# A change to a kernel

A Trainium2 kernel in raw Bass. Each change is traced through the code before it is run; then its result is given, and at the end why.

## The inputs

The reference program's inputs, by name, type and shape:

~~~text
x: float32 [8, 128, 256]
fside_S2_0: float32 [128]
ctx_2048: float32 [8, 128, 256]
L0_attn_W_q: float32 [256, 256]
L0_attn_W_kv: float32 [256, 256]
L0_attn_W_o: float32 [256, 256]
L0_xattn_k: float32 [16, 256]
L0_ffn_W1: float32 [8, 256, 512]
L0_ffn_b1: float32 [8, 512]
L0_ffn_W2: float32 [8, 512, 512]
L0_ffn_b2: float32 [8, 512]
L0_ffn_W3: float32 [8, 512, 256]
L0_ffn_b3: float32 [8, 256]
L0_ffn_Wg: float32 [256, 8]
L0_ffn_bg: float32 [8]
L1_attn_Wqa: float32 [256, 192]
L1_attn_Wqb: float32 [192, 2048]
L1_attn_Wkva: float32 [256, 128]
L1_attn_Wkvb: float32 [64, 3072]
L1_attn_Wo: float32 [2048, 256]
L1_xattn_wq: float32 [256, 256]
L1_xattn_bq: float32 [256]
L1_xattn_wkv: float32 [512, 256]
L1_xattn_bkv: float32 [512]
L1_xattn_wp: float32 [256, 256]
L1_xattn_bp: float32 [256]
L1_ffn_w_gate: float32 [1024, 256]
L1_ffn_w_up: float32 [1024, 256]
L1_ffn_w_down: float32 [256, 1024]
~~~

## The kernel

This version passes the check below. Parts that the changes do not touch are left out, as marked.

~~~python
from contextlib import ExitStack
import numpy as np
import concourse.bass as bass
from concourse import mybir
P = 128
NT = 8
D = 256
DC = D // P
NE = 8
FH = 512
FC = FH // P
CH = 8
# ... lines 13 to 16 left out
H4 = 16
QL = 192
S4 = float(np.float32(P) ** np.float32(-0.5))
SLOTS = 2 * P
PAIRS = NT
SINGLES = NE - 1
ET = PAIRS + SINGLES
ROWS = PAIRS * SLOTS + SINGLES * P
TILE = [j // 2 + PAIRS * (j % 2) for j in range(ET)]
# ... lines 26 to 33 left out
F16 = mybir.dt.float16
# ... lines 35 to 38 left out
def shape_constants():
# ... lines 40 to 47 left out
    for h in range(16):
        for k in range(8):
            s = slice(16 * h, 16 * h + 16)
# ... lines 51 to 69 left out
    parts["before"] = np.tile(np.tril(np.ones((NE, NE))).reshape(1, -1), (P, 1))
# ... lines 71 to 75 left out
    return np.concatenate(list(parts.values()), 1).astype(np.float32), at
CONST_AT = shape_constants()[1]
def decoder_kernel(nc, a, out):
    with ExitStack() as ctx:
        named = {}
        def sem(name):
            if name not in named:
                named[name] = ctx.enter_context(nc.semaphore(name))
            return named[name]
        def sb(name, shape, dt=F32, scope=ctx):
            return scope.enter_context(nc.sbuf_tensor(name, shape, dt))
        bank = [ctx.enter_context(nc.psum_tensor(f"bank{k}", [P, 512], F32)) for k in range(8)]
        ncol = max(hi for _, hi in CONST_AT.values())
        nlate = min(CONST_AT[name][0] for name in EARLY)
        const = sb("const", [P, nlate])
        cst = {name: const[:, lo:hi] for name, (lo, hi) in CONST_AT.items() if name not in EARLY}
        x = sb("x", [P, NT, D])
# ... lines 93 to 105 stand in the diff
        st = sb("st", [P, NT, 6])
        mv = sb("mv", [P, NT, 2])
# ... lines 108 to 121 left out
        sb3 = ExitStack()
        b3 = sb("b3", [NE, D], F32, sb3)
        sb3.close()
        bv5 = sb("bv5", [P, D], F32)
        swg = ExitStack()
        wg = sb("wg", [P, DC, NE], F32, swg)
        swg.close()
# ... lines 129 to 154 left out
        sx = ExitStack()
        xn = sb("xn", [P, NT, D], F32, sx)
        xnT = sb("xnT", [P, DC, NT, P], F32, sx)
        sx.close()
        sx = ExitStack()
        sb("xn_place", [P, NT, D], F32, sx)
        combT = sb("combT", [NE, NT, P], F32, sx)
        sx.close()
        sx = ExitStack()
        xg = sb("xg", [P, 2, 2, D], F32, sx)
        xgT = sb("xgT", [P, 2, 2, DC, SLOTS], F16, sx)
        yb = sb("yb", [P, 2, 2, D], F32, sx)
        hf = sb("hf", [P, 2, 2 * SLOTS], F32, sx)
        sx.close()
        sb("row_place", [P, 2, NT, D])
        s3 = ExitStack()
        WE = 2 * 2 * FH + FC * D + 2 * FH
        wraw = sb("wraw", [P, 2, WE // 2], F32, s3)
        s3e = ExitStack()
        early = sb("early", [P, NE // 2, 2, WE], F16, s3e)
        const12 = sb("const12", [P, ncol - nlate], F32, s3e)
        cst.update({name: const12[:, lo - nlate:hi - nlate] for name, (lo, hi) in CONST_AT.items() if name in EARLY})
        s1, s2 = ExitStack(), ExitStack()
# ... lines 178 to 193 left out
        s1.close()
# ... lines 195 to 201 left out
        wvT = sb("wvT", [P, H4, 64], F32, s2)
        wo4b = sb("wo4b", [P, H4 // 2, D], F32, s2)
        s2.close()
        s3e.close()
        wsp = sb("wsp", [P, NE, 2, WE], F16, s3)
        h1 = sb("h1", [P, 2, FC, SLOTS], F16, s3)
        h2 = sb("h2", [P, 2, FC, SLOTS], F16, s3)
        s4w = ExitStack()
        wqa = sb("wqa", [P, DC, 2 * P], F32, s4w)
        wkva = sb("wkva", [P, DC, P], F32, s4w)
        s4w.close()
# ... lines 213 to 219 stand in the diff
        ew = sb("ew", [P, 2, DC, D], F32)
        kx2 = sb("kx2", [P, DC, NT, 2, P], F32)
        vpad = sb("vpad", [P, NT, H4, 32], F32)
        bkm = sb("bkm", [P, DC, 2], F32)
        bq5 = sb("bq5", [P, DC], F32)
        bp5 = sb("bp5", [P, D], F32)
        eqf = sb("eqf", [P, 4, D], F32)
# ... lines 227 to 234 stand in the diff
        rk = sb("rk", [P, 2, 64], F32, s4)
        rq = sb("rq", [P, 2, 2, 4, 64], F32, s4)
        qs = sb("qs", [P, 2, H4, P], F32, s4)
        qT = sb("qT", [P, 2, H4, P], F32, s4)
        sm = sb("sm", [P, 2, H4, P], F32, s4)
        nm = sb("nm", [P, 2, H4], F32, s4)
        rsum = sb("rsum", [P, 2, H4], F32, s4)
        rinv = sb("rinv", [P, 2, H4], F32, s4)
        sy = ExitStack()
# ... lines 244 to 250 stand in the diff
        xiT = sb("xiT", [P, DC, NT, P], BF16, s56)
        fw = sb("fw", [P, 3, 2048], F32, s56)
# ... lines 253 to 262 left out
        i5 = sb("i5", [P, 2, H4], F32, s5)
# ... lines 264 to 269 left out
        s5.close()
        s6 = ExitStack()
# ... lines 272 to 277 left out
        fhT = sb("fhT", [P, 2, 8, P], BF16, s6)
# ... lines 279 to 284 stand in the diff
        W2 = slice(2048, 4096)
# ... lines 286 to 298 left out
        def prep4_moves():
            yield wab[:, 0].rearrange("p h n -> p (h n)"), bank[5][:]
            yield wab[:, 1].rearrange("p h n -> p (h n)"), bank[6][:]
# ... lines 302 to 308 stand in the diff
        block = ctx.enter_context(nc.Block())
        @block.sync
        def _(sp):
# ... lines 312 to 342 left out
            for i, name in enumerate(("L0_ffn_b1", "L0_ffn_b2")):
                sp.dma_start(b12[32 * i:32 * i + 32, :], a[name].rearrange("e (c p) -> (e c) p", p=P)).then_inc(sem("gate_loaded"), 16)
            for e in range(NE):
# ... lines 346 to 350 left out
                if e == 2:
# ... lines 352 to 354 left out
                    sp.dma_start(wo4b[:], a["L1_attn_Wo"][P * H4 // 2:].rearrange("(h v) n -> v h n", v=P)).then_inc(sem("w4p_loaded"), 16)
                    sp.wait_ge(sem("skip_added"), 4)
                    sp.dma_start(wo4a[:], a["L1_attn_Wo"][0:P * H4 // 2].rearrange("(h v) n -> v h n", v=P)).then_inc(sem("w4p_loaded"), 16)
# ... lines 358 to 367 left out
            sp.wait_ge(sem("prep4_psum"), 8)
# ... lines 369 to 380 stand in the diff
                    sp.wait_ge(sem("xgT_psum"), j + 1)
                    rows_in(j + 2)
                rows_out(j)
            sp.wait_ge(sem("l3_psum"), ET)
            sp.wait_ge(sem(f"gathered{NT // 2 - 1}"), 16 * 4)
            for i, name in enumerate(("L1_xattn_wq", "L1_xattn_wp")):
# ... lines 387 to 391 left out
            for i, (name, c) in enumerate((("L1_ffn_w_gate", 8), ("L1_ffn_w_up", 8), ("L1_ffn_w_down", 2))):
# ... lines 393 to 398 left out
        def _(pool):
# ... lines 400 to 402 left out
            def split_low(k):
                e, half = k // 2, k % 2
                cols = slice(2048 * half, 2048 * half + 2048)
                if k < POOL_HALVES:
                    pool.wait_ge(sem("w_hi_pool"), k + 1)
                else:
                    pool.wait_ge(sem("w_hi"), k - POOL_HALVES + 1)
                for q in range(QUARTERS):
                    part = slice(cols.start + 512 * q, cols.start + 512 * q + 512)
                    last = nc.gpsimd.tensor_tensor(wsp[:, e, 1, part], wraw[:, half, 512 * q:512 * q + 512], wsp[:, e, 0, part], ALU.subtract)
                last.then_inc(sem("w_split"), 1)
            for k in range(POOL_HALVES):
                pool.wait_ge(sem("w_loaded_odd" if k % 2 else "w_loaded_even"), (16 if k % 2 else 32) * (k // 2 + 1))
                for q in range(QUARTERS):
                    part = slice(2048 * (k % 2) + 512 * q, 2048 * (k % 2) + 512 * q + 512)
                    last = nc.gpsimd.tensor_copy(wsp[:, k // 2, 0, part], wraw[:, k % 2, 512 * q:512 * q + 512])
# ... lines 419 to 421 left out
            for lo, hi in ((0, 12), (12, ROWS // P)):
                pool.dma_start(xs[P * lo:P * hi, :].rearrange("(b p) d -> p b d", p=P), zeros[:, 0:hi - lo]).then_inc(sem("zero_filled"), 16)
# ... lines 424 to 426 left out
            for h in range(HG):
                if h >= 2:
                    pool.wait_ge(sem("conv_psum"), 2 * (h - 1))
                for c in range(DC):
                    g = slice(CH * h, CH * h + CH)
# ... lines 432 to 439 left out
            pool.wait_ge(sem("route_ready"), 4)
# ... lines 441 to 446 stand in the diff
                for r in range(2):
# ... lines 448 to 460 left out
            def divide(i, j):
                u, hs = j // 4, slice(4 * (j % 4), 4 * (j % 4) + 4)
# ... lines 463 to 465 left out
            def pair4(i, after):
                for j in range(8):
                    if after is not None and j >= 1:
                        rope_q(after, (j - 1) // 4, (j - 1) % 4)
                    if j >= 2:
                        divide(i, j - 2)
                if after is not None:
                    rope_q(after, 1, 3)
# ... lines 474 to 488 left out
        def _(act):
            def preload(function):
                nc.scalar.activation(unread[:], cst["ident"][0:1, 0:1], function)
            def deviation(n, lo=0, hi=NT):
                act.wait_ge(sem("ln_var"), n)
                if n < 4:
                    nc.scalar.activation(sd[:, lo:hi], ve[:, lo:hi], ACT.Sqrt).then_inc(sem("ln_sd"), 1)
                else:
                    nc.scalar.activation(sd[:, lo:hi], ve[:, lo:hi], ACT.Ln).then_inc(sem("ln_log"), 1)
                    act.wait_ge(sem("ln_log"), n - 3)
                    nc.scalar.activation(rs[:].rearrange("p t k -> p k t")[:, 0, lo:hi], sd[:, lo:hi], ACT.Exp, scale=-0.5).then_inc(sem("ln_sd"), 1)
            def xnT_copies(s):
                for half in range(2):
                    act.wait_ge(sem("xnT_psum"), 4 * (s - 1) + 2 * half + 1)
                    nc.scalar.copy(xnT[:, 0, 4 * half:4 * half + 4, :].rearrange("p t s -> p (t s)"), bank[2 * half][:]).then_inc(sem("xnT_act"), 1)
            def split_high(k):
                e, half = k // 2, k % 2
                act.wait_ge(sem("w_loaded_odd" if half else "w_loaded_even"), (16 if half else 32) * (e + 1))
                nc.scalar.copy(wsp[:, e, 0, 2048 * half:2048 * half + 2048], wraw[:, half, :]).then_inc(sem("w_hi"), 1)
            deviation(1)
            act.wait_ge(sem("prep1_psum"), 1)
            nc.scalar.copy(woT[:].rearrange("p c n -> p (c n)"), bank[4][:]).then_inc(sem("prep1_ready"), 1)
            for c in range(DC):
                act.wait_ge(sem("prep1_psum"), c + 2)
                nc.scalar.copy(toF[:, c, :], bank[5 + c][:]).then_inc(sem("prep1_ready"), 1)
            xnT_copies(1)
            def norms(half):
                act.wait_ge(sem("ss_done"), 4 * half + 4)
                cols = slice(P * half, P * half + P)
                nc.scalar.activation(sn[:, cols], ss[:, cols], ACT.Sqrt).then_inc(sem("norm_ready"), 1)
            for t in range(NT):
# ... lines 520 to 523 left out
                nc.scalar.copy(qk[:, t, :], bank[t % 4][:]).then_inc(sem("qk_ready"), 1)
# ... lines 525 to 527 left out
            nc.scalar.copy(toO[:, 0:2, :].rearrange("p c n -> p (c n)"), bank[7][:]).then_inc(sem("prep1_ready"), 1)
            act.wait_ge(sem("prep1_psum"), 5)
            nc.scalar.copy(toO[:, 2, :], bank[4][:, 0:D]).then_inc(sem("prep1_ready"), 1)
            nc.scalar.copy(identb[:], cst["ident"]).then_inc(sem("prep1_ready"), 1)
            norms(1)
            for t in range(NT):
# ... lines 534 to 536 left out
                nc.scalar.copy(kqT[:, t % 4, :], bank[4 + t % 4][:]).then_inc(sem("kqT_ready"), 1)
# ... lines 538 to 544 left out
            nc.scalar.copy(bT[:], bank[4][:, 0:64]).then_inc(sem("gate_act"), 1)
# ... lines 546 to 554 left out
            for k in range(2):
                act.wait_ge(sem("gate_psum"), k + 4)
                nc.scalar.copy(combT[:, 4 * k:4 * k + 4, :].rearrange("p t s -> p (t s)"), bank[5 + k][0:NE, :]).then_inc(sem("gate_act"), 1)
            moves4 = list(prep4_moves())
            def prep(lo, hi):
                for k in range(lo, hi):
                    act.wait_ge(sem("prep4_psum"), k + 1)
                    nc.scalar.copy(*moves4[k]).then_inc(sem("prep4_act"), 1)
# ... lines 563 to 569 left out
            act.sem_inc(sem("h1_f32"), CREDIT)
            act.sem_inc(sem("h2_f32"), CREDIT)
            act.sem_inc(sem("y_ready"), CREDIT)
# ... lines 573 to 576 left out
            def hidden(layer, j):
                n, u = SIZES[j], j % 2
                e = act.value_load(eid[0:1, TILE[j]:TILE[j] + 1], min_val=0, max_val=NE - 1)
                nc.scalar.copy(be[:, layer - 1, u, :], bT[:, bass.ds(e * FC + 32 * (layer - 1), FC)]).then_inc(sem("bias_ready"), 1)
                act.wait_ge(sem("bias_ready"), 2 * j + layer)
                for p in range(2):
                    act.wait_ge(sem(f"l{layer}_psum"), 2 * j + p + 1)
                    act.wait_ge(sem("h2_lo" if layer == 1 else "h1_lo"), 2 * j + p + 1)
# ... lines 585 to 588 left out
            def expert_out(j):
                n, u = SIZES[j], j % 2
                act.wait_ge(sem("l3_psum"), j + 1)
                act.wait_ge(sem(f"y{u}_stored"), j // 2 * 16 + 16)
                nc.scalar.copy(yb[:, u, 0:n // P].rearrange("p b d -> p (b d)"), bank[4 + u][:, 0:D * n // P]).then_inc(sem("y_ready"), 1)
# ... lines 594 to 600 stand in the diff
                    hidden(1, j + 1)
                expert_out(j)
            nc.scalar.preload_act_table_set("natural_log_exp_and_others")
            def xnT_pair(i):
                act.wait_ge(sem("xnT_psum"), 12 + i + 1)
                nc.scalar.copy(xnT[:, :, 2 * i:2 * i + 2, :].rearrange("p c t s -> p c (t s)"),
# ... lines 607 to 619 left out
            xnT_pair(0)
            deviation(5, 2, 4)
# ... lines 622 to 629 stand in the diff
            def exps(i, u, g):
                act.wait_ge(sem("nm_ready"), i * 8 + (4 * u + g + 1))
# ... lines 632 to 634 left out
            def queries(i, j):
                u, g = j // 4, j % 4
                act.wait_ge(sem("q4_psum"), i * 8 + (j + 1))
                nc.scalar.copy(qs[:, u, 4 * g:4 * g + 4, :].rearrange("p h n -> p (h n)"), bank[1 + g % 2][:]).then_inc(sem("q4_copied"), 1)
            def pair4(i, after):
                for j in range(8):
                    u, g = j // 4, j % 4
                    act.wait_ge(sem("t4_psum"), i * 8 + (j + 1))
                    nc.scalar.copy(qT[:, u, 4 * g:4 * g + 4, :].rearrange("p h n -> p (h n)"), bank[3 + g % 2][:]).then_inc(sem("qT_ready"), 1)
                    if j == 0:
                        act.wait_ge(sem("kT_psum"), i + 1)
                        nc.scalar.copy(kT[:].rearrange("p u s -> p (u s)"), bank[0][:, 2 * P:4 * P]).then_inc(sem("kT_ready"), 1)
                    if after is not None:
                        if j == 0:
                            query_latents(after)
                        else:
                            queries(after, j - 1)
                    if j >= 2:
                        exps(i, (j - 2) // 4, (j - 2) % 4)
                if after is not None:
                    queries(after, 7)
                exps(i, 1, 2)
                exps(i, 1, 3)
# ... lines 658 to 664 stand in the diff
            xnT_pair(1)
            queries(0, 0)
# ... lines 667 to 683 left out
            nc.scalar.copy(ewT[:].rearrange("p w c n -> p (w c n)"), bank[6][:].bitcast(BF16)).then_inc(sem("prep5_act"), 1)
            act.wait_ge(sem("prep5_psum"), 10)
            nc.scalar.copy(ewb[:], bank[7][:, 0:D]).then_inc(sem("prep5_act"), 1)
# ... lines 687 to 689 left out
            def xiT_copy(s):
                act.wait_ge(sem("xiT_psum"), 2 * (s - 5) + 1)
                nc.scalar.copy(xiT[:, 0].rearrange("p t s -> p (t s)"), bank[4 if s == 5 else 0][:].bitcast(BF16)).then_inc(sem("xiT_ready"), 1)
# ... lines 693 to 698 left out
            for half in range(2):
                act.wait_ge(sem("prep5_psum"), half + 11)
                nc.scalar.copy(sx5[:, 4 * half:4 * half + 4, :].rearrange("p t s -> p (t s)"), bank[half][:]).then_inc(sem("prep5_act"), 1)
# ... lines 702 to 709 left out
            def most_turned(p):
                act.wait_ge(sem("nT_psum"), p + 1)
                nc.scalar.copy(n4s[:, p % 2, :], bank[0][:, 0:P]).then_inc(sem("nT_ready"), 1)
# ... lines 713 to 718 left out
            def sums_out(p):
                act.wait_ge(sem("pv5_psum"), p + 1)
                nc.scalar.copy(oTs[:, p % 2, :], bank[4][:]).then_inc(sem("oTs_ready"), 1)
            def outputs5(p):
                act.wait_ge(sem("oiT_psum"), p + 1)
                nc.scalar.copy(oiT[:, p % 2].rearrange("p c s -> p (c s)"), bank[5][:, 0:P].bitcast(BF16)).then_inc(sem("oiT_ready"), 1)
# ... lines 725 to 736 left out
            def ternary_copy(k):
# ... lines 738 to 740 left out
                nc.scalar.copy(dst, b16).then_inc(sem("w6T_ready"), 1)
# ... lines 742 to 756 left out
            def turned(i, u):
                act.wait_ge(sem("fhT_psum"), i * 2 + (u + 1))
                nc.scalar.copy(fhT[:, u].rearrange("p c s -> p (c s)"), bank[6][:].bitcast(BF16)).then_inc(sem("fhT_ready"), 1)
# ... lines 760 to 771 left out
        def _(dve):
# ... lines 773 to 777 left out
            def rsqrt_refined(v, root, r, tmp):
                if root is not None:
# ... lines 780 to 792 left out
            def normalise(s, n, lo, hi):
                for t in range(lo, hi):
                    dve.wait_ge(sem("ln_stats"), NT * (s - 1) + t + 1)
                    nc.vector.bn_aggr(mv[:, t, :], st[:, t, :]).then_inc(sem("ln_mean"), 1)
                dve.wait_ge(sem("ln_mean"), NT * (s - 1) + hi)
                nc.vector.tensor_scalar(ve[:, lo:hi], mv[:, lo:hi, 1], EPS, None, ALU.add).then_inc(sem("ln_var"), 1)
                dve.wait_ge(sem("ln_sd"), n)
                r2 = rs[:].rearrange("p t k -> p k t")
                rsqrt_refined(ve[:, lo:hi], sd[:, lo:hi] if n < 4 else None, r2[:, :, lo:hi], nw[:, :, lo:hi])
                for t in range(lo, hi):
                    nc.vector.tensor_scalar(xn[:, t, :], x[:, t, :], mv[:, t, 0:1], rs[:, t, 1:2], ALU.subtract, ALU.mult).then_inc(sem("xn_ready"), 1)
# ... lines 804 to 814 left out
            def inverse_norms(half):
                cols = slice(P * half, P * half + P)
# ... lines 817 to 849 left out
            for k in range(4):
                two = slice(2 * k, 2 * k + 2)
# ... lines 852 to 854 left out
            for k in range(4):
                two = slice(2 * k, 2 * k + 2)
# ... lines 857 to 861 left out
            for h in range(HG):
                g = slice(CH * h, CH * h + CH)
# ... lines 864 to 890 left out
            nc.vector.tensor_tensor(lg[:], lg[:], gm[:].unsqueeze(2).to_broadcast([P, NT, NE]), ALU.subtract).then_inc(sem("route_ready"), 1)
# ... lines 892 to 925 left out
            burst((nc.vector.scalar_tensor_tensor(cum[:, 1, 1:NE + 1], cum[:, 0, 1:NE + 1], -2.0 / SLOTS, cum[:, 1, 1:NE + 1], ALU.mult, ALU.add),
                   nc.vector.tensor_tensor(seg[:, 0, :], cum[:, 0, 1:NE + 1], cum[:, 0, 0:NE], ALU.subtract),
# ... lines 928 to 931 left out
            then(nc.vector.tensor_tensor(seg[:, 2, :], seg[:, 2, :], cum[:, 0, 1:NE + 1], ALU.subtract))
# ... lines 933 to 944 left out
            def split_low(k):
                cols = slice(2048 * (k % 2), 2048 * (k % 2) + 2048)
                dve.wait_ge(sem("w_hi"), k - POOL_HALVES + 1)
                nc.vector.tensor_tensor(wsp[:, k // 2, 1, cols], wraw[:, k % 2, :], wsp[:, k // 2, 0, cols], ALU.subtract).then_inc(sem("w_split_dve"), 1)
            for k in range(10, 14):
                split_low(k)
            for k in range(4):
# ... lines 952 to 960 stand in the diff
                n, u = SIZES[j], j % 2
                hi, lo = (packed(xgT[:, u], n)[:, part].rearrange("p c n -> p (c n)") for part in range(2))
                dve.wait_ge(sem("xgT_psum"), j + 1)
                nc.vector.tensor_copy(hi, bank[6][:, 0:DC * n]).then_inc(sem("xgT_hi"), 1)
                dve.wait_ge(sem("xgT_hi"), j + 1)
                nc.vector.tensor_tensor(lo, bank[6][:, 0:DC * n], hi, ALU.subtract).then_inc(sem("xgT_split"), 1)
            def split_hidden(layer, j):
                n = SIZES[j]
                h = packed((h1 if layer == 1 else h2)[:], n)
                for p in range(2):
                    hi, lo = (h[:, part, 2 * p:2 * p + 2, :].rearrange("p f n -> p (f n)") for part in range(2))
                    dve.wait_ge(sem(f"h{layer}_f32"), 2 * j + p + (1 + CREDIT))
                    nc.vector.tensor_copy(hi, hf[:, p, 0:2 * n]).then_inc(sem("h_hi"), 1)
                    dve.wait_ge(sem("h_hi"), 4 * j + 2 * layer + p - 1)
                    nc.vector.tensor_tensor(lo, hf[:, p, 0:2 * n], hi, ALU.subtract).then_inc(sem(f"h{layer}_lo"), 1)
# ... lines 976 to 978 left out
            for j in range(ET):
                split_hidden(2, j)
                if j + 1 < ET:
                    split_hidden(1, j + 1)
                if j + 2 < ET:
                    split_rows(j + 2)
            dve.wait_ge(sem("l3_psum"), ET)
# ... lines 986 to 989 left out
            for k in range(4):
                dve.wait_ge(sem("prep5_psum"), k + 1)
                nc.vector.tensor_tensor(vpad[:, 2 * k:2 * k + 2, :, 0:16], bank[VALUE_BANKS[k]][:].rearrange("p (t h d) -> p t h d", t=2, d=16),
                                        bv5[:].rearrange("p (h d) -> p h d", d=16).unsqueeze(1).to_broadcast([P, 2, H4, 16]), ALU.add).then_inc(sem("v5_ready"), 1)
# ... lines 994 to 1007 left out
            def project_head(p):
                dve.wait_ge(sem("o_psum"), p + 1)
                heads = bank[1][:].rearrange("p (h d) -> p h d", h=H4)
                then(nc.vector.reciprocal(i5[:, p % 2, :].unsqueeze(2), heads[:, :, 16:17]))
                nc.vector.tensor_tensor(o5[:, p % 2, :].rearrange("p (h d) -> p h d", h=H4), heads[:, :, 0:16],
                                        i5[:, p % 2, :].unsqueeze(2).to_broadcast([P, H4, 16]), ALU.mult).then_inc(sem("o5_read"), 1)
                dve.wait_ge(sem("o5_read"), p + 1)
            def project_rest(p):
# ... lines 1016 to 1018 left out
                then(nc.vector.tensor_scalar(oq[:, p % 2, :], o5[:, p % 2, :], osc[:, p, 2:3], ROUND, ALU.mult, ALU.add))
# ... lines 1020 to 1025 stand in the diff
                sn_ = cst["sin"].rearrange("p (f two) -> p f two", two=2)
                turned = rk[:, 1].rearrange("p (f two) -> p f two", two=2)
# ... lines 1028 to 1035 left out
            dve.sem_inc(sem("pT_ready"), 2)
            dve.sem_inc(sem("x4_added"), 1)
# ... lines 1038 to 1043 stand in the diff
                then(nc.vector.tensor_scalar(dst_scale, largest, 1.0 / 127.0, 1e-8 if floor else EPS, ALU.mult, ALU.max if floor else ALU.add))
                then(nc.vector.reciprocal(dst_inverse, dst_scale))
            def quantise_weights(part):
                ew4 = ew[:].rearrange("p w c n -> p (w c) n")
                if part == 0:
# ... lines 1049 to 1051 left out
                elif part == 1:
# ... lines 1053 to 1056 left out
                elif part == 2:
# ... lines 1058 to 1064 left out
            def pair4(i, after):
                for j, (u, g) in enumerate(steps):
                    hs = slice(4 * g, 4 * g + 4)
                    dve.wait_ge(sem("s4_psum"), i * 8 + (j + 1))
                    nc.vector.scalar_tensor_tensor(sm[:, u, hs, :], bank[5 + g % 2][:].rearrange("p (h n) -> p h n", h=4), S4, causal,
# ... lines 1070 to 1083 stand in the diff
                quantise_weights(i)
                for u in range(2):
# ... lines 1086 to 1091 stand in the diff
                nc.vector.tensor_copy(pT[:, u, 4 * g:4 * g + 4, :].rearrange("p h n -> p (h n)"), bank[3 + g % 2][:]).then_inc(sem("pT_ready"), 1)
            for i in range(NT // 2):
# ... lines 1094 to 1205 left out
        def _(pe):
# ... lines 1207 to 1223 left out
            for ic in range(DC):
                for w, src in enumerate((wq, wkv)):
# ... lines 1226 to 1239 left out
            for part in range(3):
                dst = (bank[7][:, 0:D], bank[7][:, D:2 * D], bank[4][:, 0:D])[part]
                for oc in range(DC):
                    last = nc.tensor.matmul(dst, cst["inverse"][:, 384 * oc + P * part:384 * oc + P * part + P], woT[:, oc, :],
                                            start=(oc == 0), stop=(oc == DC - 1))
                if part:
# ... lines 1246 to 1254 left out
            for t in range(NT):
# ... lines 1256 to 1259 left out
                for part in range(2):
                    nc.tensor.matmul(b[:, P * part:P * part + P], qk[:, t, D + P * part:D + P * part + P], cst["upper"], start=True, stop=True)
                for part in range(2):
                    last = nc.tensor.transpose(b[:, D + P * part:D + P * part + P], qk[:, t, P * part:P * part + P], ident)
# ... lines 1264 to 1300 left out
            for k, m in enumerate(("upper", "ones")):
# ... lines 1302 to 1314 left out
            for j in range(8):
                for k in range(2):
                    rows = slice(64 * k, 64 * k + 64)
                    last = nc.tensor.matmul(bank[5 + k][:, 64 * j:64 * j + 64], wqbT[rows, j, 0:P], wkT[rows, j, :], start=True, stop=True)
                    if j == 7:
                        last.then_inc(sem("prep4_psum"), 1)
            pe.wait_ge(sem("prep4_act"), 1)
            for j in range(8):
                for k in range(2):
                    rows = slice(64 * k, 64 * k + 64)
                    last = nc.tensor.matmul(bank[7 - 2 * k][rows, 64 * j:64 * j + 64], wqbT[rows, j, P:QL], wkT[rows, j, :], start=True, stop=True)
                    if j == 7:
# ... lines 1327 to 1339 stand in the diff
                pe.wait_ge(sem(f"xg{u}_loaded"), j // 2 * 16 + 16)
# ... lines 1341 to 1345 left out
            def expert_weights(e, cols, chunks):
                return [wsp[:, bass.ds(e, 1), part, cols].rearrange("p e (c n) -> p (e c) n", c=chunks) for part in range(2)]
            passes = ((0, 0), (0, 1), (1, 0))
            def layer(n_layer, j, e):
# ... lines 1350 to 1352 left out
                for p in range(2):
                    b = bank[2 * (n_layer - 1) + p]
                    pe.wait_ge(sem(f"h{n_layer}_f32"), 2 * j + p + 1)
                    for f in range(2 * p, 2 * p + 2):
                        for c in range(chunks):
                            if n_layer == 1:
                                pe.wait_ge(sem("xgT_split"), j + 2)
                            elif f == 0:
                                pe.wait_ge(sem("h1_lo"), 2 * j + c // 2 + 1)
                            for a_, b_ in passes:
                                last = nc.tensor.matmul(b[:, n * (f % 2):n * (f % 2) + n], w[a_][:, c, P * f:P * f + P], inp[:, b_, c, :],
                                                        start=(c == 0 and a_ + b_ == 0), stop=(c == chunks - 1 and a_ == 1))
                    last.then_inc(sem(f"l{n_layer}_psum"), 1)
            def layer3(j, e):
                n = SIZES[j]
                w = expert_weights(e, W3, FC)
                rows = packed(h2[:], n)
                pe.wait_ge(sem("y_ready"), j + 1)
                for b in range(n // P):
                    for c in range(FC):
                        if b == 0:
                            pe.wait_ge(sem("h2_lo"), 2 * j + c // 2 + 1 + CREDIT)
                        for a_, b_ in passes:
                            last = nc.tensor.matmul(bank[4 + j % 2][:, D * b:D * b + D], rows[:, b_, c, P * b:P * b + P], w[a_][:, c, :],
                                                    start=(c == 0 and a_ + b_ == 0), stop=(c == FC - 1 and a_ == 1))
# ... lines 1378 to 1386 left out
            for j in range(ET):
                e, e_next = e_next, expert_of(j + 1) if j + 1 < ET else None
                layer(2, j, e)
                if j + 1 < ET:
                    layer(1, j + 1, e_next)
                layer3(j, e)
                if j + 2 < ET:
# ... lines 1394 to 1403 left out
            pe.wait_ge(sem("y_ready"), ET + CREDIT)
            for k in range(4):
# ... lines 1406 to 1408 left out
                for ic in range(DC):
                    last = nc.tensor.matmul(bank[KEY_BANKS[k]][:], wkvT[:, ic, P * c:P * c + P],
# ... lines 1411 to 1417 stand in the diff
                    for k in range(2):
# ... lines 1419 to 1439 left out
            def four_heads(b):
                return b.rearrange("p (h w n) -> p h w n", h=4, w=2)
# ... lines 1442 to 1456 stand in the diff
                if j < 2:
# ... lines 1458 to 1465 left out
            def scores(i, u, g):
                pe.wait_ge(sem("qT_ready"), i * 8 + (4 * u + g + 1))
                pe.wait_ge(sem("kT_ready"), i + 1)
# ... lines 1469 to 1480 left out
                last.then_inc(sem("pt4_psum"), 1)
# ... lines 1482 to 1490 stand in the diff
                pairs = pT[:, u].rearrange("p (j odd) s -> p odd j s", odd=2)
                for k in range(2):
                    for odd in range(2):
# ... lines 1494 to 1502 stand in the diff
                turn_q(i, 0, 0)
                turn_keys(i)
                turn_q(i, 0, 1)
                if after is not None:
                    pe.wait_ge(sem("kT_ready"), i + 1)
                    latents(after)
                for j in range(1, 8):
# ... lines 1510 to 1512 left out
                    if after is not None:
                        if j % 2:
                            queries_low(after, j - 1)
                        queries_high(after, j - 1)
# ... lines 1517 to 1519 left out
                if after is not None:
                    queries_high(after, 7)
                turn_p(i, 1, 0)
                values(i, 0, after)
# ... lines 1524 to 1530 stand in the diff
                    turn_kv(after, 0)
                output(i, 0, 0, 4)
                output(i, 0, 4, 8)
# ... lines 1534 to 1540 stand in the diff
                    turn_kv(after, 1)
                output(i, 1, 6, 8)
# ... lines 1543 to 1601 left out
            def queries_keys(p):
# ... lines 1603 to 1613 left out
                for c in range(DC):
                    for r in range(4):
                        rows = slice(32 * r, 32 * r + 32)
                        last = nc.tensor.matmul(bank[r][:, D * c:D * c + D], q5T[rows, c, p, :], kx2[rows, c, p].rearrange("p a s -> p (a s)"), start=True, stop=True)
# ... lines 1618 to 1622 left out
            def keys_queries(p):
# ... lines 1624 to 1630 left out
                for j in range(4):
                    c, par = j // 2, j % 2
                    for r in range(4):
                        rows = slice(32 * r, 32 * r + 32)
                        nc.tensor.matmul(bank[4 + r][:, P * j:P * j + P], kx2[rows, c, p, par, :], q5T[rows, c, p, :], start=True, stop=False)
                    for r in range(4):
                        rows = slice(32 * r, 32 * r + 32)
                        last = nc.tensor.matmul(bank[4 + r][:, P * j:P * j + P], cst["spot"][rows, P * j:P * j + P], n4s[rows, p % 2, :], start=False, stop=True)
# ... lines 1639 to 1706 left out
            def gate_up(i, u, before):
                for k in range(4):
                    if k == 2 and before is not None:
# ... lines 1710 to 1739 left out
def kernel(**inputs):
# ... lines 1741 to 1754 left out
    wqb = by_half(inputs["L1_attn_Wqb"].reshape(QL, H4, P).transpose(1, 2, 0))
    wkvb = inputs["L1_attn_Wkvb"].reshape(64, H4, 192).transpose(1, 2, 0)
    wk = by_half(wkvb[:, 0:64])
    host["wqbT"] = np.ascontiguousarray(wqb[:, :, 0:64].transpose(0, 2, 1, 3).reshape(P, 8 * QL))
# ... lines 1759 to 1773 left out
~~~

## The check

Each version is built for the chip and then run in the instruction-level simulator with its race detector on. The run must end, and the outputs must be finite and agree with the reference within bounds. A version can fail by a data race, a semaphore race, a deadlock, NaN or inf, wrong values, a read of memory that it has not written, or a refusal by the build. The simulator fills memory that was never written with NaN and refuses most reads of bytes that still belong to an earlier tile. The race detector takes semaphore waits and drains, with what follows from them, as order. Queue order serves between TensorE's matmuls and transposes, except in the row-tile case below; on another engine it does not order a compute instruction's write after an earlier compute instruction's read, whatever the distance. It also counts as data races, when nothing orders them, two engines on one PSUM bank and 32-partition quadrant, reads included; two matmuls from different row tiles of one tiling mode into one bank and quadrant; and two Pool instructions in which different Q7 cores both read or both write the same 16 partitions, the cores being counted from each operand's start partition. A wait on an engine's compute instruction covers its earlier compute instructions. Most reads of SBUF or PSUM bytes last written under another tensor's name are refused, padding included.

## Change 1, to the kernel above

~~~diff
--- before.py
+++ after.py
@@ -93,13 +93,16 @@
         s2c = ExitStack()
         cx = sb("cx", [P, NT, D], F32, s2c)
         s2c.close()
-        wo4a = sb("wo4a", [P, H4 // 2, D])
-        wvo = wo4a
+        s4o = ExitStack()
+        wo4a = sb("wo4a", [P, H4 // 2, D], F32, s4o)
+        s4o.close()
+        wvo = sb("wvo", [P, H4 // 2, 2, D], F16)
         sc = ExitStack()
         cxT = sb("cxT", [P, DC, NT, P], F32, sc)
         sc.close()
         sc = ExitStack()
         wab = sb("wab", [P, 3, 8, 64], F32, sc)
+        rope_wab = wab
         sb("wab_rest", [P, 512], F32, sc)
         sc.close()
         sb("context_place", [P, DC, NT, P])
@@ -213,7 +216,7 @@
         s3.close()
         s4 = ExitStack()
         sq4 = ExitStack()
-        wqb = sb("wqb", [P, 3, 2, 8, 64], F32, sq4)
+        wqb = sb("wqb", [P, 2, 3, 2, 8, 64], F16, sq4)
         wkvT = sb("wkvT", [P, DC, 512], F32, sq4)
         sq4.close()
         wraw_end = sb("wraw_end", [P, 2, DC, 8, P])
@@ -227,8 +230,7 @@
         eqi = sb("eqi", [P, 4, D], BF16)
         esc = sb("esc", [P, 3, 4], F32)
         ediag = sb("ediag", [P, DC, P], F32)
-        ql0 = sb("ql0", [P, 2, P], F32, s4)
-        ql1 = sb("ql1", [P, 2, P], F32, s4)
+        ql = sb("ql", [P, 2, 2, 2, P], F16, s4)
         kvT = sb("kvT", [P, 2, P], F32, s4)
         kvr = sb("kvr", [P, 2, P], F32, s4)
         kT = sb("kT", [P, 2, P], F32, s4)
@@ -244,7 +246,7 @@
         yg = sb("yg", [P, NT, 2, D], F32, sy)
         sy.close()
         pT = sb("pT", [P, 2, H4, P], F32, s4)
-        oT = sb("oT", [P, 2, H4 // 2, P], F32, s4)
+        oT = sb("oT", [P, 2, 2, H4 // 2, P], F16, s4)
         s4.close()
         s56, s5 = ExitStack(), ExitStack()
         xi = sb("xi", [P, NT, D], BF16, s56)
@@ -279,6 +281,7 @@
         s6.close()
         s56.close()
         CREDIT = 2
+        TILE_LOWS = 2 * ET
         VALUE_BANKS, KEY_BANKS, QUERY_BANKS = (6, 7, 0, 1), (2, 6, 7, 1), (6, 7, 4, 5)
         W1 = slice(0, 1024)
         W3 = slice(1024, 2048)
@@ -302,7 +305,7 @@
             yield wab[0:64, 2].rearrange("p h n -> p (h n)"), bank[7][0:64, :]
             yield wab[64:P, 2].rearrange("p h n -> p (h n)"), bank[5][64:P, :]
             for k, b in enumerate((6, 7, 5, 6)):
-                yield wvo[:, 2 * k:2 * k + 2, :].rearrange("p j n -> p (j n)"), bank[b][:]
+                yield wvo[:, 2 * k:2 * k + 2, 0, :], bank[b][:].rearrange("p (j n) -> p j n", j=2)
         def packed(halves, n):
             count = halves.shape[2]
             return halves.rearrange("p a c n -> p a (c n)")[:, :, 0:count * n].rearrange("p a (c n) -> p a c n", c=count)
@@ -369,12 +372,13 @@
             sp.dma_start(wqa[:], a["L1_attn_Wqa"].rearrange("(c p) n -> p c n", p=P)).then_inc(sem("w4_loaded"), 16)
             sp.dma_start(wkva[:], a["L1_attn_Wkva"].rearrange("(c p) n -> p c n", p=P)).then_inc(sem("w4_loaded"), 16)
             sp.wait_ge(sem("w_split_dve"), 6)
-            sp.dma_start(wqb[:, :, 1].rearrange("p c h n -> p c (h n)"), a["wqb_rope"].rearrange("p (c n) -> p c n", c=3)).then_inc(sem("w4_loaded"), 16)
             sp.dma_start(wkvT[:], a["wkvT"].rearrange("(c p) n -> p c n", p=P)).then_inc(sem("context5_loaded"), 16)
             sp.dma_start(bv5[:], a["L1_xattn_bkv"][D:2 * D].partition_broadcast(P)).then_inc(sem("context5_loaded"), 16)
             with nc.allow_non_contiguous_dma(reason="one value per partition"):
                 sp.dma_start(bk5[:], a["L1_xattn_bkv"][0:D].rearrange("(c p) -> p c", p=P)).then_inc(sem("context5_loaded"), 16)
             sp.wait_ge(sem("wab_moved"), 1)
+            sp.dma_start(wab[:].rearrange("p c h n -> p c (h n)"), a["wqb_rope"].rearrange("p (c n) -> p c n", c=3)).then_inc(sem("w4_loaded"), 16)
+            sp.wait_ge(sem("wab_moved"), 3)
             sp.dma_start(cxT[:].rearrange("p c t s -> p (c t s)"), a["ctxT"]).then_inc(sem("cxT_loaded"), 16)
             for j in range(ET):
                 if j + 2 < ET:
@@ -441,6 +445,14 @@
             for t in range(NT):
                 for r in range(2):
                     pool.indirect_dma_start(xs[:, :], bass.IndirectOffsetOnAxis(ap=pos[:, r, t:t + 1], axis=0), xn[:, t, :], None).then_inc(sem("scattered"), 16)
+            fold, turn = (wqb[:, :, :, half].rearrange("p a c h n -> p a c (h n)") for half in range(2))
+            staged = wab[:].rearrange("p c h n -> p c (h n)")
+            pool.wait_ge(sem("w_hi"), 13)
+            nc.gpsimd.tensor_tensor(fold[:, 1], staged, fold[:, 0], ALU.subtract).then_inc(sem("wab_moved"), 1)
+            pool.wait_ge(sem("w4_loaded"), 48)
+            nc.gpsimd.tensor_copy(turn[:, 0], staged).then_inc(sem("wab_moved"), 1)
+            pool.wait_ge(sem("wab_moved"), 2)
+            nc.gpsimd.tensor_tensor(turn[:, 1], staged, turn[:, 0], ALU.subtract).then_inc(sem("wab_moved"), 1)
             pool.wait_ge(sem("y0_stored"), 16 * (ET // 2 + 2))
             pool.wait_ge(sem("y1_stored"), 16 * (ET // 2 + 1))
             for t in range(NT):
@@ -594,7 +606,7 @@
             preload(ACT.Gelu)
             hidden(1, 0)
             act.wait_ge(sem("w_split_dve"), 6)
-            nc.scalar.copy(wqb[:, :, 0].rearrange("p c h n -> p c (h n)"), wab[:].rearrange("p c h n -> p c (h n)")).then_inc(sem("wab_moved"), 1)
+            nc.scalar.copy(wqb[:, 0, :, 0].rearrange("p c h n -> p c (h n)"), wab[:].rearrange("p c h n -> p c (h n)")).then_inc(sem("w_hi"), 1)
             for j in range(ET):
                 hidden(2, j)
                 if j + 1 < ET:
@@ -622,8 +634,7 @@
             act.sem_inc(sem("q4_copied"), 2)
             def query_latents(i):
                 act.wait_ge(sem("lat_psum"), i + 1)
-                nc.scalar.copy(ql0[:].rearrange("p u s -> p (u s)"), bank[0][:, 0:2 * P])
-                nc.scalar.copy(ql1[:].rearrange("p u s -> p (u s)"), bank[0][:, 2 * P:4 * P]).then_inc(sem("lat_copied"), 1)
+                nc.scalar.copy(ql[:, 0].rearrange("p w u s -> p (w u s)"), bank[0][:]).then_inc(sem("lat_copied"), 1)
             def key_latents(i, u):
                 act.wait_ge(sem("kv_psum"), i * 2 + (u + 1))
                 nc.scalar.copy(kvT[:, u, :], bank[0][:, 0:P]).then_inc(sem("kvT_ready"), 1)
@@ -658,7 +669,7 @@
                 for u in range(2):
                     for k in range(2):
                         act.wait_ge(sem("pv_psum"), i * 4 + (2 * u + k + 1))
-                        nc.scalar.copy(oT[:, u, 4 * k:4 * k + 4, :].rearrange("p h n -> p (h n)"), bank[7 if k == 0 else 0][:]).then_inc(sem("oT_ready"), 1)
+                        nc.scalar.copy(oT[:, u, 0, 4 * k:4 * k + 4, :].rearrange("p h n -> p (h n)"), bank[7 if k == 0 else 0][:]).then_inc(sem("oT_ready"), 1)
                     if after is not None:
                         key_latents(after, u)
             query_latents(0)
@@ -952,9 +963,12 @@
                 dve.wait_ge(sem("gate_psum"), k + 6)
                 xt = x[:, 2 * k:2 * k + 2, :].rearrange("p t d -> p (t d)")
                 nc.vector.tensor_tensor(xt, xt, bank[k][:], ALU.add).then_inc(sem("b3_added"), 1)
+            for k, (hi, b) in enumerate(list(prep4_moves())[4:]):
+                dve.wait_ge(sem("prep4_act"), k + 5)
+                nc.vector.tensor_tensor(wvo[:, 2 * k:2 * k + 2, 1, :], b, hi, ALU.subtract).then_inc(sem("b3_added"), 1)
             split_low(14)
             split_low(15)
-            dve.wait_ge(sem("b3_added"), 4)
+            dve.wait_ge(sem("b3_added"), 8)
             dve.sem_inc(sem("h2_lo"), CREDIT)
             dve.sem_inc(sem("xgT_split"), 1)
             def split_rows(j):
@@ -1020,6 +1034,14 @@
                 if p >= 2:
                     dve.wait_ge(sem("oiT_psum"), p - 1)
                 nc.vector.tensor_scalar(oi[:, p % 2, :], oq[:, p % 2, :], -ROUND, None, ALU.add).then_inc(sem("oi_ready"), 1)
+            def latents_low(i):
+                dve.wait_ge(sem("lat_copied"), i + 1)
+                nc.vector.tensor_tensor(ql[:, 1].rearrange("p w u s -> p (w u s)"), bank[0][:], ql[:, 0].rearrange("p w u s -> p (w u s)"),
+                                        ALU.subtract).then_inc(sem("h1_lo"), 1)
+            def heads_low(i, u, k):
+                dve.wait_ge(sem("oT_ready"), i * 4 + (2 * u + k + 1))
+                hi, lo = (oT[:, u, part, 4 * k:4 * k + 4, :].rearrange("p h n -> p (h n)") for part in range(2))
+                nc.vector.tensor_tensor(lo, bank[7 if k == 0 else 0][:], hi, ALU.subtract).then_inc(sem("h2_lo"), 1)
             def rope_k(i, u):
                 kv = bank[0][:, P:2 * P]
                 pe_ = kv[:, 64:128].rearrange("p (f two) -> p f two", two=2)
@@ -1038,6 +1060,8 @@
             for i in range(NT // 2):
                 add_experts(i)
                 normalise(4, 4 + i, 2 * i, 2 * i + 2)
+                if i == 1:
+                    latents_low(0)
                 if i >= 2:
                     rope_k(0, i - 2)
             def scales(dst_scale, dst_inverse, largest, floor):
@@ -1070,14 +1094,19 @@
                                                    ALU.mult, ALU.add).then_inc(sem("s4_masked"), 1)
                     dve.wait_ge(sem("s4_masked"), i * 8 + (j + 3))
                     nc.vector.tensor_reduce(nm[:, u, hs], sm[:, u, hs, :], AX.X, ALU.max, negate=True).then_inc(sem("nm_ready"), 1)
+                    if j == 0 and after is not None:
+                        latents_low(after)
                     if j >= 2:
                         invert(i, j - 2)
                     if j >= 3:
                         copy_pT(i, j - 3)
                 invert(i, 6)
                 invert(i, 7)
-                for j in range(5, 8):
+                for j in range(5, 7):
                     copy_pT(i, j)
+                for half in range(2):
+                    heads_low(i, 0, half)
+                copy_pT(i, 7)
                 if after is None:
                     for t in range(NT - 2):
                         stats(5, t)
@@ -1086,6 +1115,9 @@
                     if after is not None:
                         rope_k(after, u)
                     add_tile(i, u)
+                    if u == 0:
+                        for half in range(2):
+                            heads_low(i, 1, half)
             def copy_pT(i, j):
                 u, g = steps[j]
                 dve.wait_ge(sem("pt4_psum"), i * 8 + (j + 1))
@@ -1327,13 +1359,15 @@
                         last.then_inc(sem("prep4_psum"), 1)
             for k, b in enumerate((6, 7, 5, 6)):
                 pe.wait_ge(sem("prep4_act"), k + 2)
+                if k == 3:
+                    pe.wait_ge(sem("b3_added"), 5)
                 for j in range(2):
                     for odd in range(2):
                         h = 4 * k + 2 * j + odd
                         last = nc.tensor.matmul(bank[b][64 * odd:64 * odd + 64, D * j:D * j + D], wvT[:, h, :], (wo4a, wo4b)[h // 8][:, h % 8, :], start=True, stop=True)
                 last.then_inc(sem("prep4_psum"), 1)
             pe.wait_ge(sem("prep4_act"), 8)
-            pe.wait_ge(sem("b3_added"), 4)
+            pe.wait_ge(sem("b3_added"), 8)
             pe.wait_ge(sem("route_ready"), 5)
             def turn_rows(j):
                 n, u = SIZES[j], j % 2
@@ -1411,7 +1445,7 @@
                                             cxT[:, ic, 4 * half:4 * half + 4, :].rearrange("p t s -> p (t s)"), start=(ic == 0), stop=(ic == DC - 1))
                 last.then_inc(sem("prep5_psum"), 1)
             pe.wait_ge(sem("w4_loaded"), 48)
-            pe.wait_ge(sem("wab_moved"), 1)
+            pe.wait_ge(sem("wab_moved"), 3)
             def turn_pair(i):
                 pe.wait_ge(sem("xn_ready"), 3 * NT + 2 * i + 2)
                 for c in range(DC):
@@ -1442,15 +1476,19 @@
             def queries_low(i, j):
                 u = j // 4
                 if j == 0:
-                    pe.wait_ge(sem("lat_copied"), i + 1)
+                    pe.wait_ge(sem("h1_lo"), TILE_LOWS + i + 1)
                 pe.wait_ge(sem("q4_copied"), i * 8 + (j + 2))
-                for k in range(2):
-                    a_, rows = 4 * (j % 4 // 2), slice(64 * k, 64 * k + 64)
-                    nc.tensor.matmul(four_heads(bank[1 + k][:]), ql1[rows, u, :], wqb[rows, 2, :, a_:a_ + 4, :].rearrange("p w h n -> p h w n"), start=True, stop=False)
+                for a, w in passes:
+                    for k in range(2):
+                        a_, rows = 4 * (j % 4 // 2), slice(64 * k, 64 * k + 64)
+                        nc.tensor.matmul(four_heads(bank[1 + k][:]), ql[rows, a, 1, u, :], wqb[rows, w, 2, :, a_:a_ + 4, :].rearrange("p w h n -> p h w n"),
+                                         start=(a + w == 0), stop=False)
             def queries_high(i, j):
                 u, k, a_ = j // 4, j % 2, 4 * (j % 4 // 2)
-                nc.tensor.matmul(four_heads(bank[1 + k][:]), ql0[:, u, :], wqb[:, k, :, a_:a_ + 4, :].rearrange("p w h n -> p h w n"),
-                                 start=False, stop=True).then_inc(sem("q4_psum"), 1)
+                for a, w in passes:
+                    last = nc.tensor.matmul(four_heads(bank[1 + k][:]), ql[:, a, 0, u, :], wqb[:, w, k, :, a_:a_ + 4, :].rearrange("p w h n -> p h w n"),
+                                            start=False, stop=(a == 1))
+                last.then_inc(sem("q4_psum"), 1)
             def turn_q(i, u, g):
                 pe.wait_ge(sem("roped"), i * 8 + (4 * u + g + 1))
                 j = 4 * u + g
@@ -1482,9 +1520,9 @@
             def values(i, u, after):
                 pe.wait_ge(sem("x4_added"), i * 2 + (u + 1))
                 if after is None:
-                    pe.wait_ge(sem("oT_ready" if u else "kT_ready"), i * 4 + 2 if u else i + 1)
+                    pe.wait_ge(sem("h2_lo" if u else "kT_ready"), TILE_LOWS + CREDIT + i * 4 + 2 if u else i + 1)
                 elif u == 0:
-                    pe.wait_ge(sem("lat_copied"), after + 1)
+                    pe.wait_ge(sem("h1_lo"), TILE_LOWS + after + 1)
                 else:
                     pe.wait_ge(sem("kvr_ready"), after * 2 + 1)
                 pe.wait_ge(sem("pT_ready"), i * 8 + (4 * u + 6))
@@ -1494,9 +1532,10 @@
                         last = nc.tensor.matmul(bank[7 if k == 0 else 0][64 * odd:64 * odd + 64, :], kvr[:, u, 0:64], pairs[:, odd, 4 * k:4 * k + 4, :], start=True, stop=True)
                     last.then_inc(sem("pv_psum"), 1)
             def output(i, u, lo, hi):
-                pe.wait_ge(sem("oT_ready"), i * 4 + (2 * u + 1 + (lo >= 4)))
+                pe.wait_ge(sem("h2_lo"), TILE_LOWS + CREDIT + i * 4 + (2 * u + 1 + (lo >= 4)))
                 for j in range(lo, hi):
-                    last = nc.tensor.matmul(bank[7][:, 0:D], oT[:, u, j, :], wvo[:, j, :], start=(j == 0), stop=(j == H4 // 2 - 1))
+                    for a, w in passes:
+                        last = nc.tensor.matmul(bank[7][:, 0:D], oT[:, u, a, j, :], wvo[:, j, w, :], start=(j + a + w == 0), stop=(j == H4 // 2 - 1 and a == 1))
                 if hi == H4 // 2:
                     last.then_inc(sem("out4_psum"), 1)
             def pair4(i, after):
@@ -1524,7 +1563,7 @@
                 turn_p(i, 1, 1)
                 turn_p(i, 1, 2)
                 if after is not None:
-                    pe.wait_ge(sem("oT_ready"), i * 4 + 2)
+                    pe.wait_ge(sem("h2_lo"), TILE_LOWS + CREDIT + i * 4 + 2)
                     key_latents(after, 0)
                 turn_p(i, 1, 3)
                 if after is not None:
@@ -1534,7 +1573,7 @@
                 values(i, 1, after)
                 output(i, 1, 0, 4)
                 if after is not None:
-                    pe.wait_ge(sem("oT_ready"), i * 4 + 4)
+                    pe.wait_ge(sem("h2_lo"), TILE_LOWS + CREDIT + i * 4 + 4)
                     key_latents(after, 1)
                 output(i, 1, 4, 6)
                 if after is not None:
~~~

### Trace

**1. Hunks, in order.**
- `wo4a` becomes scoped and `wvo` is a separate F16 `[P, 8, 2, D]`. `wqb` becomes F16 with a leading high/low dimension.
- `ql0`/`ql1` become F16 `ql`, `oT` gains a part dimension, and `TILE_LOWS = 30`. `prep4_moves` writes part 0 of `wvo`.
- sp loads the rope weights into `wab`, then waits `wab_moved` 3 before loading `cxT`.
- Pool gets three new instructions. The ACT fold copy now increments `w_hi`.
- ACT copies latents and heads into the high parts. DVE computes the low parts of `wvo`, `ql` and `oT`, on `b3_added`, `h1_lo` and `h2_lo`.
- PE gets three-pass products and new wait values.

**2. Space and aliasing.**
- Old `wo4a` is 8·256·4 = 8192 bytes and `wvo` is 8·2·256·2 = 8192, so they can share the place.
- `wqb` is 12288 before and after. `ql` is 2·2·2·128·2 = 2048, against two times 1024. `oT` is 8192 both ways. There is no growth.
- Does writing `wvo` destroy `wo4a` before it is read? Move k writes bytes 2048k to 2048k+2048, which are heads 2k and 2k+1 of `wo4a`.
- k=0 destroys heads 0,1 after PE group 0, which read 0..3; group 1 reads 4..7, untouched. k=1 destroys 2,3. k=2 destroys 4,5 after group 2, which follows group 1 on PE. Groups 2 and 3 read `wo4b`.
- The DVE low writes stay in the same 1024-byte cells and wait for `prep4_act` k+5. All `wvo` reads are of bytes written as `wvo`.

**3. Operand shapes.**
- `wvo[:, 2k:2k+2, 0, :]` is `[P,2,256]` and the bank view is `[P,2,256]`.
- `bank[0][:]` has 512 columns and `ql[:, 0]` flattens to 2·2·128 = 512. Columns 0..255 go to w=0 (the old `ql0`), the rest to w=1 (the old `ql1`).
- `wqb[:, w, k, :, a_:a_+4, :]` is `[P,2,4,64]`, turned to `p h w n`, matching `four_heads`. Both matmul operands are F16.
- Each DVE subtract has one PSUM input. Pool touches only SBUF. The narrow outputs are in SBUF.

**4. Bank 6 in prep4.**
- Group 0 uses bank 6 and so does group 3. DVE now reads bank 6 after ACT's copy.
- PE at k=3 waits `b3_added` 5. Four increments are the b3 adds, so the fifth is the low part for k=0.
- The reuse of bank 5 at k=2 waits `prep4_act` 4, the last move of `wab`; DVE reads none of those.
- `turn_rows` and later work wait `b3_added` 8, which covers banks 7, 5 and 6.

**5. Can that wait form a cycle?**
- DVE must pass `split_low(10..13)` and `gate_psum` 6..9 to reach the fifth increment.
- The old PE code waited `b3_added` 4 right after the group loop, so the `gate_psum` increments precede it.
- `split_low(13)` needs ACT's high copy 13. A cycle needs that copy to wait for `prep4_psum` 8; ACT's calls of `prep` and `split_high` are left out, so this is not settled.
- The new block also precedes `split_low(14)` and needs `prep4_act` 8. High copies 14 and 15 need the raw halves freed by splits 12 and 13, which are done by then. No printed line closes a loop.

**6. `w_hi` at 13.**
- Does 13 name the fold copy? It does if `POOL_HALVES` is 4: ACT then makes 12 high copies and the fold is the thirteenth. The constant is left out. DVE's waits use `k - POOL_HALVES + 1`, at most 12 on that reading.
- All increments come from ACT in order, so the wait would be unambiguous.

**7. The `wab` round trip.**
- ACT reads `wab` for the fold high; Pool waits `w_hi` 13, subtracts, and gives `wab_moved` 1. sp then writes the rope weights, ordered after both readers.
- Pool waits `w4_loaded` 48 = three DMAs of 16, all required. Copy gives 2; Pool waits 2; subtract gives 3. sp waits 3 and then loads `cxT` over the same bytes.
- `wqb` lies over `wraw`. ACT waited `w_split_dve` 6, so DVE's reads are over. Pool's own old reads precede the later raw loads, which precede ACT's copies, which precede `w_hi` 13.
- Every part of `wqb` is written: fold high by ACT, fold low, turn high and turn low by Pool. PE waits `wab_moved` 3.
- Deadlock? ACT's fold follows `hidden(1, 0)`, as before, so its rows were already requested before sp's old wait. Pool stands after its scatters, and nothing on PE or DVE for tile 0 needs Pool's new work. sp resumes at 3 and feeds tile 2.

**8. Semaphore bases.**
- `h1_lo` rises by 2 per tile: 30 in all, no credit printed. `h2_lo` has 2 + 30 = 32.
- Waits use `TILE_LOWS + i + 1` = 31 for the first latents and `TILE_LOWS + CREDIT + ...` = 33 for the first heads. Both bases match. DVE alone increments them.

**9. Latents, bank 0.**
- First trip: ACT copies and gives `lat_copied` 1; DVE subtracts and gives `h1_lo` 31; `queries_low(0, 0)` waits 31.
- Does `key_latents(0, 0)` overwrite bank 0 too early? The prologue is left out. ACT runs `queries(0, 0)` soon after `query_latents(0)`, suggesting that PE passes the 31 wait first, but no printed line proves it.
- Middle trip, i=1, after=2: PE waits `kT_ready` 2, runs `latents(2)`, and `queries_low(2, 0)` waits 33. DVE gives that after its j=0 maximum, which needs the first scores; lines 1510 to 1512 are left out and stand before the query calls. `values(1, 0, 2)` also waits 33 before writing bank 0.
- ACT's next overwrite of `ql` follows `lat_psum`, which follows PE's wait for DVE's reads.

**10. Heads, banks 7 and 0.**
- i=0: `values(0,0)` fills 7 and 0, ACT copies, DVE gives 33 and 34. `output(0,0,0,4)` waits 33 and `key_latents` waits 34 before touching bank 0.
- DVE placed `heads_low(i, 0, ...)` after `copy_pT(i, 6)` and before `copy_pT(i, 7)`. `values(i,0)` needs `pT_ready` i·8+6, which is four copies plus the credit of 2, all earlier. `turn_p(i,1,3)` follows PE's wait for 34, which needs no copy 7.
- For u=1, DVE does `rope_k(after, 0)`, `add_tile(i, 0)`, then the lows. `values(i,1)` waits `x4_added` and `kvr_ready`, both given before DVE blocks. `key_latents(after, 1)` waits the fourth low, then `rope_k(after, 1)` follows on DVE.
- Last, i=3: `values(3,1)` waits 32+12+2 = 46, and `output(3,1,4,...)` waits 48, closing both banks.

**11. Accumulation flags.**
- Passes run (0,0), (0,1), (1,0). `queries_low` starts only on the first; rows 0..63 use bank 1 and rows 64..127 bank 2, so row tiles stay apart. `queries_high` never starts and stops on a=1.
- `output` starts at j=0, a=w=0 only and stops at j=7, a=1. The split calls resume the same group in bank 7, while the latents between them use bank 0.
- The dropped product is low times low. Small weights leave low parts near F16's subnormal spacing, an absolute error of about 3e-8, slight against these values.

**12. Weighing.** No printed line shows a fault. The riskiest new access is DVE's second read of bank 0 in `latents_low`, closed in the loop by `pe.wait_ge(sem("h1_lo"), TILE_LOWS + after + 1)` and at the start by the same count in `queries_low`. What remains open is the unseen prologue order (a race) and the unseen ACT order in prep4 (a deadlock). The forecast is a pass.

Verdict before the run: it passes the check (chance of passing: 80 in 100).

### Result

The version passed the check.

## Why change 1 passed

A near version deadlocked:

~~~text
DeadlockException: Deadlock detected!
simulate(): machine quiescent with 42 timeline(s) still parked — deadlock:
  core 0 I-12066: parked on SemWait { wait: SyncWait { sync_type: semaphore, id: 128, ant_name: Some("x4_added"), wait_mode: sem_ge_imm, wait_value: Some(2), wait_reg: None }, receive_overhead_ns: 12 }
  core 0 I-1836: parked on SemWait { wait: SyncWait { sync_type: semaphore, id: 191, ant_name: Some("pv_psum"), wait_mode: sem_ge_imm, wait_value: Some(3), wait_reg: None }, receive_overhead_ns: 8 }
[cut]
~~~

From that version to this one:

~~~diff
--- before.py
+++ after.py
@@ -1115,8 +1115,8 @@
                     if after is not None:
                         rope_k(after, u)
+                    add_tile(i, u)
                     if u == 0:
-                        heads_low(i, 1, 0)
-                        heads_low(i, 1, 1)
-                    add_tile(i, u)
+                        for half in range(2):
+                            heads_low(i, 1, half)
             def copy_pT(i, j):
                 u, g = steps[j]
~~~

The fragile place is the spot in DVE's `pair4` where the low parts of the second tile's heads are made. `heads_low(i, 1, half)` waits for `oT_ready`, which ACT gives after `pv_psum`. PE gives that in `values(i, 1, after)`, which first waits for `x4_added` at `i * 2 + (u + 1)`. For i=0, u=1 the value is 2. The printed credit, `dve.sem_inc(sem("x4_added"), 1)`, supplies only 1, so the second must come from `add_tile(0, 0)` (its body is left out).

This version calls `add_tile(i, u)` before `if u == 0:`, so the count is given before DVE blocks.

The near version called both `heads_low` first. Its message shows I-12066 parked on `x4_added` 2, which is the count in `values(0, 1)`. I-1836 is parked on `pv_psum` 3, ACT's `i * 4 + (2 * u + k + 1)` at u=1, k=0. The message names no engines; DVE's own wait for `oT_ready` 3 is likely in the cut part. PE waits for DVE, DVE for ACT, and ACT for PE.

The rule comes from the code: an in-order queue must not wait on a result whose producer needs a later increment of that same queue. The other order closes no cycle in the printed lines: of `x4_added`, `values(0, 0)` needs only 1, the credit, and `output(0, 0, 4, 8)`, whose result `add_tile(0, 0)` presumably waits for, needs `h2_lo` 34, which `heads_low(0, 0, 1)` gives earlier on DVE.

On a chip. No chip run of this version is shown, and a pass in the simulator leaves that open.

The trace in hindsight. Step 10 decided it: "`add_tile(i, 0)`, then the lows", with `x4_added` given before DVE blocks, is the order that the near version lacked. Step 12 ranked `latents_low` as the riskiest access instead. 

Step 10 rested on the left-out body of `add_tile` and on the unseen increment of `kvr_ready`. Step 6 guessed `POOL_HALVES` as 4; steps 5 and 7 inferred how raw halves are freed and loaded; step 9 relied on an unseen prologue and pair loop.

The pass settles, for the checker, the doubts over a bank 0 race in the prologue and a cycle through the `b3_added` and `w_hi` waits. It also settles the small error that step 11 expected from F16 low parts.

To carry over. When a wait for another engine's result is added to an in-order queue, follow that result back through its producers, and check that every increment they need from this same queue, credits counted, is issued before the new wait.
